# A change to a kernel

A Trainium2 kernel in raw Bass. Each change is traced through the code before it is run; then its result is given, and at the end why.

## The inputs

The reference program's inputs, by name, type and shape:

~~~text
x: float32 [16, 512, 128]
adj: float32 [512, 512]
L0_gnn_alpha_train: float32 [512]
L0_gnn_w: float32 [128, 128]
L0_gnn_d: float32 [128]
L0_gnn_fc_in_w: float32 [128, 128]
L0_gnn_fc_in_b: float32 [128]
L1_gnn_node_vec1: float32 [512, 10]
L1_gnn_node_vec2: float32 [10, 512]
L1_gnn_W: float32 [896, 128]
L1_gnn_b: float32 [128]
~~~

## The kernel

This version passes the check below. Parts that the changes do not touch are left out, as marked.

~~~python
import concourse.bass as bass
from concourse import mybir
from contextlib import ExitStack
from math import comb
def graph_resnorm_kernel(nc, x, xT, adj, alpha, wT, dvec, fcw, bin_, nv1T, nv2, W, bout, out):
    F32 = mybir.dt.float32
    F32R = mybir.dt.float32r
    ALU = mybir.AluOpType
    ACT = mybir.ActivationFunctionType
    AX = mybir.AxisListType
    P = nc.NUM_PARTITIONS
    B, N, D = x.shape
    NT = N // P
    GB = 4
    G = B // GB
    RANK = nv1T.shape[0]
    STEPS = 8
    DT = 1.0 / STEPS
    EPS = 1e-5
    I3 = J3 = 3
    NP5 = 5
    PW = 3 * D
    NV = 4
    ctx = ExitStack()
    with ctx:
        def sb(name, shape, dt=F32):
            return ctx.enter_context(nc.sbuf_tensor(name, shape, dt))
        def pb(name, shape, dt=F32):
            return ctx.enter_context(nc.psum_tensor(name, shape, dt))
        def sem(name):
            return ctx.enter_context(nc.semaphore(name))
        def f32(ap):
            return ap.bitcast(F32)
        ident = sb("ident", [P, P])
        identdt = sb("identdt", [P, P])
        TA = [[sb(f"A{k}T_{part}", [P, NT, N], F32R) for part in ("hi", "lo")] for k in (1, 2, 3)]
        RC = [sb(f"R_{part}", [P, I3, J3 * D], F32R) for part in ("hi", "lo")]
        WC = [sb(f"WP_{part}", [P, NP5 * D], F32R) for part in ("hi", "lo")]
        wp = sb("wp", [P, NP5, D])
        wp_more = sb("wp_more", [P, 2, D])
        bias_out = sb("bias_out", [P, 2, D])
        g_bias = sb("g_bias", [P, NT, D])
# ... lines 43 to 46 left out
        eps_c = sb("eps_c", [P, 1])
        x_in = sb("x_in", [P, GB, NT * D])
        xt_in = sb("xt_in", [P, GB, N])
        xs = [sb(f"x_{part}", [P, 2, NT, D], F32R) for part in ("hi", "lo")]
        yT = [[sb(f"y{i}T_{part}", [P, 2, N], F32R) for part in ("hi", "lo")] for i in range(I3)]
        Z0 = sb("Z0", [P, NT, GB, D])
        Z1 = sb("Z1", [P, NT, GB, D])
        Z2 = [sb(f"Z2_{part}", [P, NT, GB * D], F32R) for part in ("hi", "lo")]
        U = [sb(f"U_{part}", [P, NT, GB * D], F32R) for part in ("hi", "lo")]
        x2 = sb("x2", [P, NT, GB, D])
        x2T = [sb(f"x2T_{part}", [P, 2, GB, D], F32R) for part in ("hi", "lo")]
# ... lines 58 to 66 stand in the diff
        gcol = sb("gcol", [P, NT])
        ccol = sb("ccol", [P, NT])
        dcol = sb("dcol", [P, 2])
        wT_in = sb("wT_in", [P, D])
        wTs = sb("wTs", [P, D])
        fcw_in = sb("fcw_in", [P, D])
        b_in = sb("b_in", [P, 1])
        RF = sb("RF", [P, I3, J3, D])
# ... lines 75 to 77 left out
        Vs = [sb(f"V_{part}", [P, I3, NT, NV], F32R) for part in ("hi", "lo")]
# ... lines 79 to 86 left out
        adj_in = x2[:, :, :, :].rearrange("p t b d -> p t (b d)")
        A = Z0[:, :, :, :].rearrange("p t b d -> p t (b d)")
        As = U
        CP = Z1[:, :, :, :].rearrange("p t b d -> p (t b) d")[:, 0:STEPS + 1, :]
        relu = outb[:, 0, :, :].rearrange("p b d -> p (b d)")
        left = [pb(f"left{i}", [P, 512]) for i in range(2)]
        right = [pb(f"right{i}", [P, 512]) for i in range(2)]
# ... lines 94 to 102 stand in the diff
            sem, ("ident_step", "gate_exp", "gate_step", "d_step", "a_step"))
        a_high, a_low, at_turned, t_high, t_low, t_made = map(
            sem, ("a_high", "a_low", "at_turned", "t_high", "t_low", "t_made"))
        cp_made, cp_copied, fc_made, r_level, rc_high, rc_low = map(
            sem, ("cp_made", "cp_copied", "fc_made", "r_level", "rc_high", "rc_low"))
        q_made, q_scaled, q_turned, q_copied = map(sem, ("q_made", "q_scaled", "q_turned", "q_copied"))
# ... lines 109 to 116 left out
        xs_high, xs_low, xts_high, xts_low = map(sem, ("xs_high", "xs_low", "xts_high", "xts_low"))
        y_made, o1_made, o2_made, left_drained, yT_high = map(
            sem, ("y_made", "o1_made", "o2_made", "left_drained", "yT_high"))
        right_made, inner_mid, inner_base, inner_low = map(
            sem, ("right_made", "inner_mid", "inner_base", "inner_low"))
        u_high, u_low, base_full = map(sem, ("u_high", "u_low", "base_full"))
        ln1_stat, ln1_root, ln1_norm, x2_ready, turn_made, x2T_high, x2T_low = map(
# ... lines 124 to 161 stand in the diff
        def left_use(stage, g):
            if isinstance(g, int) and g == 0:
                return left_uses(FIRST).index(stage)
            per = len(left_uses(STEADY))
            order = LAST if isinstance(g, int) and g == G else STEADY
            return per * g + (left_uses(FIRST).__len__() - per + left_uses(order).index(stage))
        def left_bank(stage, g):
# ... lines 169 to 174 stand in the diff
            return pe.matmul(bank, weights[1], moving[0], start=False, stop=last)
        def run(engine, stages):
            for stage in FIRST:
                if stage[0] in stages:
                    stages[stage[0]](0, *stage[1:])
            with engine.Fori(1, G) as g:
                for stage in STEADY:
                    if stage[0] in stages:
                        stages[stage[0]](g, *stage[1:])
            for stage in LAST:
                if stage[0] in stages:
                    stages[stage[0]](G, *stage[1:])
# ... lines 187 to 191 left out
        def _(sp):
            def load(g, b):
                n = GB * g + b
                if not (isinstance(g, int) and g == 0):
                    sp.wait_ge(inner_base, NT * GB * g + NT * (b + 1 - GB))
                sp.dma_start(x_in[:, b, :], x_v[:, bass.ds(n, 1), :].squeeze(1)).then_inc(x_loaded[b], 16)
                sp.dma_start(xt_in[:, b, :], xT_v[:, bass.ds(n, 1), :].squeeze(1)).then_inc(xt_loaded[b], 16)
# ... lines 199 to 205 stand in the diff
                load(0, b)
            sp.dma_start(nv1_in[:, :, :], nv1T.rearrange("r (t p) -> r t p", t=NT)).then_inc(nv_loaded, 16)
            sp.dma_start(nv2_in[:, :], nv2).then_inc(nv_loaded, 16)
            w_rows = W.rearrange("(m d) e -> d m e", d=D)
            sp.dma_start(wp[:, 0:3, :], w_rows[:, 0:3, :]).then_inc(wp_loaded, 16)
            sp.dma_start(wp_more[:, :, :], w_rows[:, 3:5, :]).then_inc(wp_loaded, 16)
            sp.dma_start(wp[:, 3:5, :], w_rows[:, 5:7, :]).then_inc(wp_loaded, 16)
# ... lines 213 to 221 left out
                    store(h, u)
            for i in range(2):
                sp.wait_ge(slot_free[i], 16 * (1 + G * NT // 2))
        @block.scalar
# ... lines 226 to 254 stand in the diff
            def soft(g, t):
                act.wait_ge(zneg_done, t + 1)
                nc.scalar.activation(prob[:, 0, :], relu[:, :], ACT.Exp, bias=zneg[:, t:t + 1],
                                     accum_out=zsum[:, t:t + 1]).then_inc(z_exp, 1)
                act.wait_ge(zrec_done, t + 1)
                nc.scalar.activation(prob[:, 1, :], prob[:, 0, :], ACT.Copy, scale=zrec[:, t:t + 1],
                                     accum_out=a1[:, t:t + 1]).then_inc(a_done, 1)
            def wp_high(g):
                act.wait_ge(wp_step, 2)
                nc.scalar.activation(WC[0][:, :], wp[:, :, :].rearrange("p m d -> p (m d)"),
                                     ACT.Copy).then_inc(wc_high, 1)
            def split_x(g, b):
# ... lines 267 to 273 stand in the diff
                n = GB * g + b
                act.wait_ge(xt_loaded[b], 16 * g + 16)
                if not (isinstance(n, int) and n < 2):
                    act.wait_ge(right_made, NT * (n - 1))
# ... lines 278 to 284 stand in the diff
            def inner(g, b, t):
                at = NT * (GB * g + b) + t
                act.wait_ge(right_made, at + 1)
                bank = right[t % 2]
                nc.scalar.activation(Z2[0][:, t, b * D:(b + 1) * D], bank[:, 2 * D:3 * D],
                                     ACT.Copy)
                nc.scalar.activation(Z1[:, t, b, :], bank[:, D:2 * D], ACT.Copy).then_inc(inner_mid, 1)
            def outer1(g, t):
                act.wait_ge(left_drained, left_use(("O1", t), g) + 1)
                nc.scalar.activation(U[0][:, t, :], Z1[:, t, :, :].rearrange("p b d -> p (b d)"),
                                     ACT.Copy).then_inc(u_high, 1)
# ... lines 296 to 303 stand in the diff
                                            scale=ln["r"][:, u % 2, b:b + 1])
            def scale1(g, u):
                act.wait_ge(ln1_norm, NORM * (NT * (g - 1) + u + 1))
                for b in range(GB):
                    last = scale(LN[0], b, u, x2[:, u, b, :], x2[:, u, b, :])
                last.then_inc(x2_ready, 1)
            def turned(g, u):
# ... lines 311 to 314 left out
            def mix(g, u, half):
                at = 2 * (NT * (g - 1) + u) + half
# ... lines 317 to 319 left out
                for m, factor in enumerate((a1, a2)):
                    last = nc.scalar.activation(adapt[:, m, :, :], tail_v[:, :, m * D:(m + 1) * D],
                                                ACT.Copy, scale=factor[:, u:u + 1])
                last.then_inc(tail_taken, 1)
            def scale2(g, u):
                act.wait_ge(ln2_norm, NORM * (NT * (g - 1) + u + 1))
                act.wait_ge(slot_free[u % 2], 16 * (NT // 2 * (g - 1) + u // 2 + 1))
# ... lines 327 to 335 stand in the diff
            nc.gpsimd.memset(ident[:, :], 0.0).then_inc(ident_step, 1)
            nc.gpsimd.memset(eps_c[:, :], EPS).then_inc(ident_step, 1)
            pool.wait_ge(ident_step, 2)
            nc.gpsimd.affine_select(out=ident[:, :], in_=ident[:, :], compare_op=ALU.not_equal, fill=1.0,
                                    base=0, pattern=[[-1, P]], channel_multiplier=1).then_inc(ident_step, 1)
# ... lines 341 to 350 left out
            def split_x(g, b):
                n = GB * g + b
                pool.wait_ge(xs_high, n + 1)
                nc.gpsimd.tensor_tensor(xs[1][:, b % 2, :, :].rearrange("p t d -> p (t d)"), x_in[:, b, :],
                                        f32(xs[0][:, b % 2, :, :].rearrange("p t d -> p (t d)")),
                                        ALU.subtract).then_inc(xs_low, 1)
            def split_xT(g, b):
                n = GB * g + b
                pool.wait_ge(xts_high, n + 1)
                nc.gpsimd.tensor_tensor(yT[0][1][:, b % 2, :], xt_in[:, b, :], f32(yT[0][0][:, b % 2, :]),
                                        ALU.subtract).then_inc(xts_low, 1)
            def outer1(g, t):
# ... lines 363 to 376 stand in the diff
                pool.wait_ge(tail_taken, at + 1)
                nc.gpsimd.tensor_tensor(adapt[:, 0, :, :], adapt[:, 0, :, :], adapt[:, 1, :, :],
                                        ALU.add).then_inc(adapt_sum, 1)
                pool.wait_ge(adapt_sum, at + 1)
                pool.wait_ge(mixed, MIX * (at + 1))
                nc.gpsimd.tensor_tensor(r, r, adapt[:, 0, :, :], ALU.add).then_inc(res_full, 1)
            run(pool, {"W": mix, "wp": wp_low, "splitx": split_x, "splitxT": split_xT, "O1": outer1, "base": base})
# ... lines 384 to 389 stand in the diff
            dve.wait_ge(w_loaded, 16)
            v.tensor_scalar(wTs[:, :], wT_in[:, :], dcol[:, 1:2], DT, ALU.mult, ALU.mult).then_inc(d_step, 1)
            dve.wait_ge(gate_exp, 1)
            v.tensor_scalar(esum[:, :, 1], esum[:, :, 0], 1.0, None, ALU.add).then_inc(gate_step, 1)
            dve.wait_ge(gate_step, 1)
            v.reciprocal(esum[:, :, 2], esum[:, :, 1]).then_inc(gate_step, 1)
            dve.wait_ge(gate_step, 2)
# ... lines 397 to 450 stand in the diff
                dve.wait_ge(v_step, 3 * r + 2)
                v.tensor_tensor(Vs[1][:, r, :, :], V[:, :, NV * r:NV * r + NV], f32(Vs[0][:, r, :, :]),
                                ALU.subtract).then_inc(v_step, 1)
            def power3(g, mt):
                dve.wait_ge(t_high, 2 * NT + mt + 1)
                v.tensor_tensor(TA[2][1][:, mt, :], wide[:, mt % 2, :], f32(TA[2][0][:, mt, :]),
                                ALU.subtract).then_inc(t_low, 1)
                if mt == 0:
# ... lines 459 to 472 left out
                    for k in range(STEPS + 1):
                        src = turn[:, D + STEPS - k:D + STEPS - k + 1]
# ... lines 475 to 477 left out
            def vec(g, r):
                dve.wait_ge(v_made, r + 1)
                made = turn[:, 256 + 64 * r:256 + 64 * r + NT * NV].rearrange("p (t c) -> p t c", t=NT)
# ... lines 481 to 486 left out
            def vecT(g):
# ... lines 488 to 491 left out
            def bias_part(g):
                dve.wait_ge(gb_made, 1)
                v.tensor_copy(g_bias[:, :, :].rearrange("p t d -> p (t d)"), wide[:, 1, :]).then_inc(gb_copied, 1)
            def soft(g, t):
# ... lines 496 to 502 left out
                v.tensor_scalar(zneg[:, t:t + 1], zmax[:, t:t + 1], -1.0, None, ALU.mult).then_inc(zneg_done, 1)
                dve.wait_ge(z_exp, t + 1)
                v.reciprocal(zrec[:, t:t + 1], zsum[:, t:t + 1]).then_inc(zrec_done, 1)
            def coef(g):
                dve.wait_ge(bout_loaded, 16)
                dve.wait_ge(a_done, NT)
# ... lines 509 to 515 stand in the diff
            def inner(g, b, t):
                at = NT * (GB * g + b) + t
                bank = right[t % 2]
                dve.wait_ge(inner_mid, at + 1)
                v.tensor_tensor(Z0[:, t, b, :], bank[:, 0:D], x_in[:, b, t * D:(t + 1) * D],
                                ALU.add).then_inc(inner_base, 1)
                v.tensor_tensor(Z2[1][:, t, b * D:(b + 1) * D], bank[:, 2 * D:3 * D],
                                f32(Z2[0][:, t, b * D:(b + 1) * D]), ALU.subtract).then_inc(inner_low, 1)
            def outer1(g, t):
# ... lines 525 to 527 left out
                v.tensor_tensor(z1, left_bank(("O1", t), g)[:, :], z1, ALU.add).then_inc(left_drained, 1)
            def stats(ln, src, u, step, at):
                for b in range(GB):
# ... lines 531 to 561 stand in the diff
                dve.wait_ge(o2_made, q + 1)
                dve.wait_ge(base_full, q + 1)
                v.tensor_tensor(x2[:, u, :, :].rearrange("p b d -> p (b d)"), left_bank(("O2", u), g)[:, :],
                                Z0[:, u, :, :].rearrange("p b d -> p (b d)"), ALU.add).then_inc(left_drained, 1)
            def stat1(g, u):
                dve.wait_ge(left_drained, left_use(("O2", u), g) + 1)
                stats(LN[0], x2[:, u, :, :], u, ln1_stat, STAT * (NT * (g - 1) + u))
            def norm1(g, u):
# ... lines 570 to 572 left out
            def turned(g, u):
                dve.wait_ge(x2T_high, NT * (g - 1) + u + 1)
                v.tensor_tensor(x2T[1][:, u % 2, :, :].rearrange("p b d -> p (b d)"), turn[:, :],
                                f32(x2T[0][:, u % 2, :, :].rearrange("p b d -> p (b d)")),
                                ALU.subtract).then_inc(x2T_low, 1)
# ... lines 578 to 583 stand in the diff
                    dve.wait_ge(mixed, MIX * at + n)
                    v.scalar_tensor_tensor(r, wide[:, :, n * D:(n + 1) * D], factor[:, u:u + 1], r,
                                           ALU.mult, ALU.add).then_inc(mixed, 1)
            def stat2(g, u):
                q = NT * (g - 1) + u
                dve.wait_ge(res_full, 2 * (q + 1))
                stats(LN[1], res[:, u % 2, :, :], u, ln2_stat, STAT * q)
            def norm2(g, u):
# ... lines 592 to 598 stand in the diff
        @block.tensor
        def _(pe):
            pe.wait_ge(d_step, 2)
# ... lines 602 to 637 stand in the diff
                    pe.wait_ge(rc_high, 1)
                if mt >= 2:
                    pe.wait_ge(t_low, 2 * NT + mt - 1)
                power(3, mt, wide[:, mt % 2, :])
            def vec(g, r):
# ... lines 643 to 647 left out
                src, cols, mats = (1, 2, TA[0]) if r == 0 else (r - 1, NV, TA[2])
# ... lines 649 to 656 left out
            def vecT(g):
# ... lines 658 to 662 left out
            def bias_part(g):
# ... lines 664 to 668 left out
            def soft(g, t):
# ... lines 670 to 673 left out
                pe.matmul(tail[:, :], nv1_in[:, t, :], nv2_in[:, :], start=True, stop=True).then_inc(z_made, 1)
            def left_free(stage, g):
                use = left_use(stage, g)
                if isinstance(use, int) and use < 2:
                    return
                pe.wait_ge(left_drained, use - 1)
# ... lines 680 to 687 stand in the diff
                                     [a[:, kt, :] for a in TA[i - 1]], kt == 0, kt == NT - 1)
                    last.then_inc(y_made, 1)
                return stage
            def inner(g, b, t):
                at = NT * (GB * g + b) + t
# ... lines 693 to 695 left out
                if isinstance(g, int) and b == 0 and t == 0:
                    pe.wait_ge(rc_low, 1)
                if not (isinstance(at, int) and at < 2):
                    pe.wait_ge(inner_low, at - 1)
                for i in range(I3):
                    last = three(pe, right[t % 2][:, 0:J3 * D], [a[:, b % 2, t * P:(t + 1) * P] for a in yT[i]],
                                 [a[:, i, :] for a in RC], i == 0, i == I3 - 1)
# ... lines 703 to 714 stand in the diff
                    last.then_inc(made, 1)
                return stage
# ... lines 717 to 722 stand in the diff
            def mix(g, u, half):
                q = NT * (g - 1) + u
                pe.wait_ge(x2T_low, q + 1)
                if u or half:
                    pe.wait_ge(mixed, MIX * (2 * q + half))
                    pe.wait_ge(tail_taken, 2 * q + half)
                if u == 0 and half == 0:
                    pe.wait_ge(wc_low, 1)
                for t in range(2):
                    weights = [a[:, u % 2, 2 * half + t, :] for a in x2T]
# ... lines 733 to 739 stand in the diff
           L1_gnn_node_vec1, L1_gnn_node_vec2, L1_gnn_W, L1_gnn_b):
    import numpy as np
    import concourse.bacc as bacc
    from concourse.bass_utils import run_bass_kernel_spmd
    B, N, D = x.shape
    T = 4
# ... lines 746 to 770 left out
~~~

## The check

Each version is built for the chip and then run in the instruction-level simulator with its race detector on. The run must end, and the outputs must be finite and agree with the reference within bounds. A version can fail by a data race, a semaphore race, a deadlock, NaN or inf, wrong values, a read of memory that it has not written, or a refusal by the build. The simulator fills memory that was never written with NaN and refuses most reads of bytes that still belong to an earlier tile. The race detector takes semaphore waits and drains, with what follows from them, as order. Queue order serves between TensorE's matmuls and transposes, except in the row-tile case below; on another engine it does not order a compute instruction's write after an earlier compute instruction's read, whatever the distance. It also counts as data races, when nothing orders them, two engines on one PSUM bank and 32-partition quadrant, reads included; two matmuls from different row tiles of one tiling mode into one bank and quadrant; and two Pool instructions in which different Q7 cores both read or both write the same 16 partitions, the cores being counted from each operand's start partition. A wait on an engine's compute instruction covers its earlier compute instructions. Most reads of SBUF or PSUM bytes last written under another tensor's name are refused, padding included.

## Change 1, to the kernel above

~~~diff
--- before.py
+++ after.py
@@ -58,9 +58,8 @@
         res = sb("res", [P, 2, GB, D])
         adapt = sb("adapt", [P, 2, 2, D])
         outb = sb("outb", [P, 2, GB, D])
-        LN = [dict({"st": sb(f"st{l}", [P, 2, GB, 6])},
-                   **{name: sb(f"{name}{l}", [P, 2, GB]) for name in (
-                       "msum", "mdif", "m2", "mean", "within", "between", "ve", "sd", "r0", "q", "q2", "r", "nb")})
+        LN = [dict({"st": sb(f"st{l}", [P, 2, GB, 6]), "mv": sb(f"mv{l}", [P, 2, GB, 2])},
+                   **{name: sb(f"{name}{l}", [P, 2, GB]) for name in ("sd", "r0", "q", "q2", "r", "nb")})
               for l in (1, 2)]
         alpha_in = sb("alpha_in", [P, NT])
         esum = sb("esum", [P, NT, 4])
@@ -94,9 +93,11 @@
         turn = pb("turn", [P, 512])
         wide = pb("wide", [P, 2, 512])
         tail = pb("tail", [P, 512])
+        A2_BANKS = [right[0][:, :], right[1][:, :], wide[:, 0, :], wide[:, 1, :]]
         tail_v = tail[:, :].rearrange("p (t c) -> p t c", t=2)
-        adj_loaded, w_loaded, d_loaded, fcw_loaded, b_loaded = map(
-            sem, ("adj_loaded", "w_loaded", "d_loaded", "fcw_loaded", "b_loaded"))
+        adj_loaded = [sem(f"adj_loaded{t}") for t in range(NT)]
+        w_loaded, d_loaded, fcw_loaded, b_loaded = map(
+            sem, ("w_loaded", "d_loaded", "fcw_loaded", "b_loaded"))
         alpha_loaded, nv_loaded, wp_loaded, bout_loaded = map(
             sem, ("alpha_loaded", "nv_loaded", "wp_loaded", "bout_loaded"))
         ident_step, gate_exp, gate_step, d_step, a_step = map(
@@ -124,38 +125,43 @@
             sem, ("ln1_stat", "ln1_root", "ln1_norm", "x2_ready", "turn_made", "x2T_high", "x2T_low"))
         wide_made, mixed, tail_taken, adapt_sum, res_full, ln2_stat, ln2_root, ln2_norm, out_ready = map(
             sem, ("wide_made", "mixed", "tail_taken", "adapt_sum", "res_full", "ln2_stat", "ln2_root", "ln2_norm", "out_ready"))
+        stats_seen = sem("stats_seen")
         slot_free = [sem(f"slot_free{i}") for i in range(2)]
         MIX = 3
-        STAT = 4
+        STAT = 2
         NORM = 5
-        FIRST = [("splitx", 0), ("splitxT", 0), ("y1", 0), ("splitx", 1), ("y1", 1), ("y2", 0),
-                 ("splitxT", 1), ("y2", 1), ("splitx", 2), ("R", 0, 0), ("R", 0, 1), ("R", 0, 2),
-                 ("R", 0, 3), ("splitxT", 2), ("y1", 2), ("splitx", 3), ("y2", 2), ("A3", 0),
-                 ("A3", 1), ("R", 1, 0), ("R", 1, 1), ("A3", 2), ("R", 1, 2), ("A3", 3),
-                 ("R", 1, 3), ("splitxT", 3), ("y1", 3), ("vec", 0), ("y2", 3), ("soft", 0),
-                 ("R", 2, 0), ("vec", 1), ("R", 2, 1), ("soft", 1), ("R", 2, 2), ("vec", 2),
-                 ("R", 2, 3), ("soft", 2), ("R", 3, 0), ("vecT",), ("R", 3, 1), ("soft", 3),
-                 ("wp",), ("R", 3, 2), ("g_bias",), ("R", 3, 3), ("coef",), ("base",)]
+        FIRST = [("splitx", 0), ("AT",), ("C34",), ("A",), ("y1", 0), ("A2", 0), ("C58",),
+                 ("A2", 1), ("Rsum",), ("splitx", 1), ("splitxT", 0), ("A2", 2), ("A2", 3),
+                 ("y1", 1), ("FC",), ("RC",), ("y2", 0), ("splitxT", 1), ("y2", 1), ("splitx", 2),
+                 ("R", 0, 0), ("R", 0, 1), ("R", 0, 2), ("R", 0, 3), ("splitxT", 2), ("y1", 2),
+                 ("splitx", 3), ("y2", 2), ("A3", 0), ("A3", 1), ("R", 1, 0), ("R", 1, 1),
+                 ("A3", 2), ("R", 1, 2), ("A3", 3), ("R", 1, 3), ("splitxT", 3), ("y1", 3),
+                 ("vec", 0), ("y2", 3), ("soft", 0), ("R", 2, 0), ("vec", 1), ("R", 2, 1),
+                 ("soft", 1), ("R", 2, 2), ("vec", 2), ("R", 2, 3), ("soft", 2), ("wp",),
+                 ("R", 3, 0), ("vecT",), ("soft", 3), ("R", 3, 1), ("gbias",), ("R", 3, 2),
+                 ("base", 0), ("coef",), ("R", 3, 3), ("base", 1), ("base", 2), ("base", 3)]
         STEADY = [("splitx", 0), ("O1", 0), ("O1", 1), ("splitx", 1), ("y1", 0), ("O1", 2),
-                  ("O1", 3), ("splitxT", 0), ("y2", 0), ("y1", 1), ("splitx", 2), ("O2", 0),
-                  ("splitxT", 1), ("y2", 1), ("stat1", 0), ("splitx", 3), ("O2", 1), ("norm1", 0),
-                  ("stat1", 1), ("O2", 2), ("norm1", 1), ("T", 0), ("R", 0, 0), ("stat1", 2),
-                  ("W", 0, 0), ("O2", 3), ("norm1", 2), ("W", 0, 1), ("R", 0, 1), ("stat1", 3),
-                  ("T", 1), ("R", 0, 2), ("stat2", 0), ("W", 1, 0), ("R", 0, 3), ("norm1", 3),
-                  ("splitxT", 2), ("y1", 2), ("norm2", 0), ("W", 1, 1), ("scale2", 0), ("y2", 2),
-                  ("R", 1, 0), ("T", 2), ("R", 1, 1), ("stat2", 1), ("W", 2, 0), ("R", 1, 2),
-                  ("norm2", 1), ("R", 1, 3), ("scale2", 1), ("splitxT", 3), ("y1", 3),
-                  ("W", 2, 1), ("y2", 3), ("R", 2, 0), ("T", 3), ("R", 2, 1), ("stat2", 2),
-                  ("R", 2, 2), ("W", 3, 0), ("norm2", 2), ("R", 2, 3), ("R", 3, 0), ("scale2", 2),
-                  ("R", 3, 1), ("R", 3, 2), ("R", 3, 3), ("W", 3, 1), ("base",), ("stat2", 3),
-                  ("norm2", 3), ("scale2", 3)]
-        LAST = [("O1", 0), ("O1", 1), ("O1", 2), ("O1", 3), ("O2", 0), ("stat1", 0), ("O2", 1),
-                ("norm1", 0), ("stat1", 1), ("T", 0), ("O2", 2), ("norm1", 1), ("W", 0, 0),
-                ("stat1", 2), ("T", 1), ("W", 0, 1), ("O2", 3), ("norm1", 2), ("stat2", 0),
-                ("stat1", 3), ("W", 1, 0), ("norm2", 0), ("T", 2), ("scale2", 0), ("W", 1, 1),
-                ("norm1", 3), ("stat2", 1), ("W", 2, 0), ("norm2", 1), ("T", 3), ("scale2", 1),
-                ("W", 2, 1), ("stat2", 2), ("W", 3, 0), ("norm2", 2), ("W", 3, 1), ("scale2", 2),
-                ("stat2", 3), ("norm2", 3), ("scale2", 3)]
+                  ("O1", 3), ("splitxT", 0), ("y2", 0), ("y1", 1), ("splitx", 2), ("splitxT", 1),
+                  ("O2", 0), ("stat1", 0), ("norm1", 0), ("y2", 1), ("scale1", 0), ("O2", 1),
+                  ("stat1", 1), ("norm1", 1), ("R", 0, 0), ("T", 0), ("scale1", 1), ("O2", 2),
+                  ("splitx", 3), ("stat1", 2), ("norm1", 2), ("W", 0, 0), ("R", 0, 1),
+                  ("scale1", 2), ("R", 0, 2), ("W", 0, 1), ("T", 1), ("stat2", 0), ("O2", 3),
+                  ("stat1", 3), ("norm1", 3), ("W", 1, 0), ("norm2", 0), ("R", 0, 3),
+                  ("scale2", 0), ("splitxT", 2), ("y1", 2), ("W", 1, 1), ("T", 2), ("scale1", 3),
+                  ("stat2", 1), ("y2", 2), ("W", 2, 0), ("norm2", 1), ("R", 1, 0), ("scale2", 1),
+                  ("R", 1, 1), ("W", 2, 1), ("T", 3), ("R", 1, 2), ("stat2", 2), ("W", 3, 0),
+                  ("norm2", 2), ("R", 1, 3), ("scale2", 2), ("splitxT", 3), ("y1", 3), ("W", 3, 1),
+                  ("y2", 3), ("stat2", 3), ("norm2", 3), ("R", 2, 0), ("scale2", 3), ("R", 2, 1),
+                  ("R", 2, 2), ("R", 2, 3), ("R", 3, 0), ("R", 3, 1), ("base", 0), ("R", 3, 2),
+                  ("base", 1), ("R", 3, 3), ("base", 2), ("base", 3)]
+        LAST = [("O1", 0), ("O1", 1), ("O1", 2), ("O1", 3), ("O2", 0), ("stat1", 0), ("norm1", 0),
+                ("O2", 1), ("scale1", 0), ("stat1", 1), ("norm1", 1), ("T", 0), ("O2", 2),
+                ("scale1", 1), ("stat1", 2), ("norm1", 2), ("W", 0, 0), ("T", 1), ("scale1", 2),
+                ("W", 0, 1), ("O2", 3), ("stat1", 3), ("W", 1, 0), ("norm1", 3), ("stat2", 0),
+                ("norm2", 0), ("T", 2), ("scale1", 3), ("W", 1, 1), ("scale2", 0), ("T", 3),
+                ("stat2", 1), ("W", 2, 0), ("norm2", 1), ("scale2", 1), ("W", 2, 1), ("stat2", 2),
+                ("W", 3, 0), ("norm2", 2), ("W", 3, 1), ("scale2", 2), ("stat2", 3), ("norm2", 3),
+                ("scale2", 3)]
         LEFT = ("y1", "y2", "O1", "O2")
         def left_uses(order):
             return [s[:2] for s in order if s[0] in LEFT]
@@ -169,6 +175,10 @@
             order = FIRST if isinstance(g, int) and g == 0 else \
                 LAST if isinstance(g, int) and g == G else STEADY
             return left[left_uses(order).index(stage) % 2]
+        def y_use(i, b, g):
+            order = FIRST if isinstance(g, int) and g == 0 else STEADY
+            ys = [s for s in order if s[0] in ("y1", "y2")]
+            return len(ys) * g + ys.index((f"y{i}", b))
         def three(pe, bank, weights, moving, first, last):
             pe.matmul(bank, weights[0], moving[0], start=first, stop=False)
             pe.matmul(bank, weights[0], moving[1], start=False, stop=False)
@@ -199,7 +209,9 @@
             def store(h, u):
                 sp.wait_ge(out_ready, NT * h + u + 1)
                 sp.dma_start(out_v[:, bass.ds(GB * h, GB), u, :], outb[:, u % 2, :, :]).then_inc(slot_free[u % 2], 16)
-            sp.dma_start(adj_in, adj.rearrange("(p t) m -> p t m", t=NT)).then_inc(adj_loaded, 16)
+            sp.dma_start(alpha_in[:, :], alpha.rearrange("(p t) -> p t", t=NT)).then_inc(alpha_loaded, 16)
+            for t in range(NT):
+                sp.dma_start(adj_in[:, t, :], adj.rearrange("(p t) m -> p t m", t=NT)[:, t, :]).then_inc(adj_loaded[t], 16)
             sp.dma_start(fcw_in[:, :], fcw).then_inc(fcw_loaded, 16)
             sp.dma_start(b_in[:, :], bin_.rearrange("(p a) -> p a", a=1)).then_inc(b_loaded, 16)
             for b in range(GB):
@@ -226,29 +238,32 @@
         def _(act):
             for dst, src, loaded in (
                     (wT_in[:, :], wT, w_loaded),
-                    (dcol[:, 0:1], dvec.rearrange("(p a) -> p a", a=1), d_loaded),
-                    (alpha_in[:, :], alpha.rearrange("(p t) -> p t", t=NT), alpha_loaded)):
+                    (dcol[:, 0:1], dvec.rearrange("(p a) -> p a", a=1), d_loaded)):
                 act.dma_start(dst, src).then_inc(loaded, 16)
             act.wait_ge(alpha_loaded, 16)
             nc.scalar.activation(esum[:, :, 0], alpha_in[:, :], ACT.Exp, scale=-1.0).then_inc(gate_exp, 1)
-            for n, (lo, hi, src) in enumerate(((1, 2, turn[:, 0:D]), (2, 3, turn[:, D:2 * D]),
-                                               (3, 5, turn[:, 2 * D:4 * D]), (5, 9, tail[:, :]))):
-                act.wait_ge(cp_made, n + 1)
+            def power_of_c(n, lo, hi, src):
+                act.wait_ge(cp_made, n)
                 nc.scalar.activation(CP[:, lo:hi, :].rearrange("p k d -> p (k d)"), src,
                                      ACT.Copy).then_inc(cp_copied, 1)
-            act.wait_ge(a_step, 2)
-            nc.scalar.activation(As[0][:, :, :], A, ACT.Copy).then_inc(a_high, 1)
+            power_of_c(1, 1, 2, turn[:, 0:D])
+            power_of_c(2, 2, 3, turn[:, D:2 * D])
+            def a_split(g):
+                for t in range(NT):
+                    nc.scalar.activation(As[0][:, t, :], A[:, t, :], ACT.Copy).then_inc(a_high, 1)
             def power_high(k, mt, bank):
                 nc.scalar.activation(TA[k - 1][0][:, mt, :], bank, ACT.Copy).then_inc(t_high, 1)
-            for mt in range(NT):
-                act.wait_ge(at_turned, mt + 1)
-                power_high(1, mt, (left + right)[mt][:, :])
-            for mt in range(NT):
+            def a_turned(g):
+                for mt in range(NT):
+                    act.wait_ge(at_turned, mt + 1)
+                    power_high(1, mt, (left + right)[mt][:, :])
+            def power2(g, mt):
                 act.wait_ge(t_made, mt + 1)
-                power_high(2, mt, (left + right)[mt][:, :])
-            act.wait_ge(r_level, STEPS + 1)
-            nc.scalar.activation(RC[0][:, :, :], RF[:, :, :, :].rearrange("p i j d -> p i (j d)"),
-                                 ACT.Copy).then_inc(rc_high, 1)
+                power_high(2, mt, A2_BANKS[mt])
+            def r_high(g):
+                act.wait_ge(r_level, STEPS + 1)
+                nc.scalar.activation(RC[0][:, :, :], RF[:, :, :, :].rearrange("p i j d -> p i (j d)"),
+                                     ACT.Copy).then_inc(rc_high, 1)
             def power3(g, mt):
                 act.wait_ge(t_made, NT + mt + 1)
                 power_high(3, mt, wide[:, mt % 2, :])
@@ -267,7 +282,7 @@
                 n = GB * g + b
                 act.wait_ge(x_loaded[b], 16 * g + 16)
                 if not (isinstance(n, int) and n < 2):
-                    act.wait_ge(y_made, 2 * n - 2)
+                    act.wait_ge(y_made, y_use(2, b - 2, g) + 1 if b >= 2 else 2 * n - 2)
                 nc.scalar.activation(xs[0][:, b % 2, :, :].rearrange("p t d -> p (t d)"), x_in[:, b, :],
                                      ACT.Copy).then_inc(xs_high, 1)
             def split_xT(g, b):
@@ -278,7 +293,7 @@
                 nc.scalar.activation(yT[0][0][:, b % 2, :], xt_in[:, b, :], ACT.Copy).then_inc(xts_high, 1)
             def y_high(i):
                 def stage(g, b):
-                    act.wait_ge(y_made, 2 * (GB * g + b) + i)
+                    act.wait_ge(y_made, y_use(i, b, g) + 1)
                     nc.scalar.activation(yT[i][0][:, b % 2, :], left_bank((f"y{i}", b), g)[:, :],
                                          ACT.Copy).then_inc(yT_high, 1)
                 return stage
@@ -296,8 +311,8 @@
             def root(ln, stat, made):
                 def stage(g, u):
                     act.wait_ge(stat, STAT * (NT * (g - 1) + u + 1))
-                    nc.scalar.activation(ln["sd"][:, u % 2, :], ln["ve"][:, u % 2, :],
-                                         ACT.Sqrt).then_inc(made, 1)
+                    nc.scalar.activation(ln["sd"][:, u % 2, :], ln["mv"][:, u % 2, :, 1], ACT.Sqrt,
+                                         bias=eps_c[:, :]).then_inc(made, 1)
                 return stage
             def scale(ln, b, u, dst, src):
                 return nc.scalar.activation(dst, src, ACT.Identity, bias=ln["nb"][:, u % 2, b:b + 1],
@@ -327,9 +342,12 @@
                 for b in range(GB):
                     last = scale(LN[1], b, u, outb[:, u % 2, b, :], res[:, u % 2, b, :])
                 last.then_inc(out_ready, 1)
-            run(act, {"A3": power3, "soft": soft, "wp": wp_high, "splitx": split_x, "splitxT": split_xT,
+            run(act, {"AT": a_turned, "A": a_split, "A2": power2, "RC": r_high,
+                      "C34": lambda g: power_of_c(3, 3, 5, turn[:, 2 * D:4 * D]),
+                      "C58": lambda g: power_of_c(4, 5, 9, tail[:, :]),
+                      "A3": power3, "soft": soft, "wp": wp_high, "splitx": split_x, "splitxT": split_xT,
                       "y1": y_high(1), "y2": y_high(2), "R": inner, "O1": outer1,
-                      "stat1": root(LN[0], ln1_stat, ln1_root), "norm1": scale1, "T": turned, "W": mix,
+                      "stat1": root(LN[0], ln1_stat, ln1_root), "scale1": scale1, "T": turned, "W": mix,
                       "stat2": root(LN[1], ln2_stat, ln2_root), "scale2": scale2})
         @block.gpsimd
         def _(pool):
@@ -363,14 +381,13 @@
                 pool.wait_ge(u_high, NT * (g - 1) + t + 1)
                 nc.gpsimd.tensor_tensor(U[1][:, t, :], Z1[:, t, :, :].rearrange("p b d -> p (b d)"),
                                         f32(U[0][:, t, :]), ALU.subtract).then_inc(u_low, 1)
-            def base(g):
+            def base(g, t):
                 if isinstance(g, int):
                     pool.wait_ge(gb_copied, 1)
-                pool.wait_ge(inner_base, NT * GB * (g + 1))
-                for t in range(NT):
-                    nc.gpsimd.tensor_tensor(
-                        Z0[:, t, :, :], Z0[:, t, :, :],
-                        g_bias[:, t, :].unsqueeze(1).to_broadcast([P, GB, D]), ALU.add).then_inc(base_full, 1)
+                pool.wait_ge(inner_base, NT * (GB * g + GB - 1) + t + 1)
+                nc.gpsimd.tensor_tensor(
+                    Z0[:, t, :, :], Z0[:, t, :, :],
+                    g_bias[:, t, :].unsqueeze(1).to_broadcast([P, GB, D]), ALU.add).then_inc(base_full, 1)
             def mix(g, u, half):
                 at = 2 * (NT * (g - 1) + u) + half
                 r = res[:, u % 2, 2 * half:2 * half + 2, :]
@@ -384,6 +401,9 @@
         @block.vector
         def _(dve):
             v = nc.vector
+            dve.wait_ge(ident_step, 3)
+            v.tensor_scalar(CP[:, 0, :], ident[:, :], 1.0, None, ALU.mult).then_inc(cp_copied, 1)
+            v.tensor_scalar(identdt[:, :], ident[:, :], DT, None, ALU.mult).then_inc(r_level, 1)
             dve.wait_ge(d_loaded, 16)
             v.tensor_scalar(dcol[:, 1:2], dcol[:, 0:1], 0.0, 1.0, ALU.max, ALU.min).then_inc(d_step, 1)
             dve.wait_ge(d_step, 1)
@@ -397,54 +417,57 @@
             v.tensor_scalar(gcol[:, :], esum[:, :, 2], 0.5 * DT, None, ALU.mult).then_inc(gate_step, 1)
             v.tensor_scalar(ccol[:, :], esum[:, :, 2], -0.5 * DT, 1.0 - DT, ALU.mult, ALU.add).then_inc(gate_step, 1)
             dve.wait_ge(gate_step, 4)
-            dve.wait_ge(adj_loaded, 16)
             for t in range(NT):
+                dve.wait_ge(adj_loaded[t], 16)
                 last = v.tensor_scalar(A[:, t, :].rearrange("p (b a) -> p b a", b=NT),
                                        adj_in[:, t, :].rearrange("p (a b) -> p b a", b=NT),
                                        gcol[:, t:t + 1], None, ALU.mult)
             last.then_inc(a_step, 1)
             dve.wait_ge(a_step, 1)
-            dve.wait_ge(ident_step, 3)
             for t in range(NT):
                 last = v.scalar_tensor_tensor(A[:, t, t * P:(t + 1) * P], ident[:, :], ccol[:, t:t + 1],
                                               A[:, t, t * P:(t + 1) * P], ALU.mult, ALU.add)
             last.then_inc(a_step, 1)
-            v.tensor_scalar(CP[:, 0, :], ident[:, :], 1.0, None, ALU.mult).then_inc(cp_copied, 1)
-            v.tensor_scalar(identdt[:, :], ident[:, :], DT, None, ALU.mult).then_inc(r_level, 1)
-            dve.wait_ge(a_high, 1)
-            v.tensor_tensor(As[1][:, :, :], A, f32(As[0][:, :, :]), ALU.subtract).then_inc(a_low, 1)
-            for mt in range(NT):
-                dve.wait_ge(t_high, mt + 1)
-                v.tensor_tensor(TA[0][1][:, mt, :], (left + right)[mt][:, :], f32(TA[0][0][:, mt, :]),
+            def a_turned(g):
+                for mt in range(NT):
+                    dve.wait_ge(t_high, mt + 1)
+                    v.tensor_tensor(TA[0][1][:, mt, :], (left + right)[mt][:, :], f32(TA[0][0][:, mt, :]),
+                                    ALU.subtract).then_inc(t_low, 1)
+            def a_split(g):
+                for t in range(NT):
+                    dve.wait_ge(a_high, t + 1)
+                    v.tensor_tensor(As[1][:, t, :], A[:, t, :], f32(As[0][:, t, :]),
+                                    ALU.subtract).then_inc(a_low, 1)
+            def power2(g, mt):
+                dve.wait_ge(t_high, NT + mt + 1)
+                v.tensor_tensor(TA[1][1][:, mt, :], A2_BANKS[mt], f32(TA[1][0][:, mt, :]),
                                 ALU.subtract).then_inc(t_low, 1)
-            dve.wait_ge(cp_copied, 5)
-            for p in range(1, STEPS):
-                dve.wait_ge(r_level, p)
-                for k in range(STEPS - p):
+            def r_sum(g):
+                dve.wait_ge(cp_copied, 5)
+                for p in range(1, STEPS):
+                    dve.wait_ge(r_level, p)
+                    for k in range(STEPS - p):
+                        acc = RF[:, k % I3, k // I3, :]
+                        last = v.scalar_tensor_tensor(acc, CP[:, p, :], DT * comb(k + p, k),
+                                                      identdt[:, :] if p == 1 else acc, ALU.mult, ALU.add)
+                    last.then_inc(r_level, 1)
+            def r_all(g):
+                dve.wait_ge(r_level, STEPS)
+                dve.wait_ge(fc_made, 3)
+                dve.wait_ge(q_made, 1)
+                for k in range(STEPS + 1):
+                    p = STEPS - k
                     acc = RF[:, k % I3, k // I3, :]
-                    last = v.scalar_tensor_tensor(acc, CP[:, p, :], DT * comb(k + p, k),
-                                                  identdt[:, :] if p == 1 else acc, ALU.mult, ALU.add)
+                    fc = wide[:, p // 4, (p % 4) * D:(p % 4 + 1) * D] if p < STEPS else turn[:, 0:D]
+                    if k == STEPS:
+                        last = v.tensor_copy(acc, fc)
+                    else:
+                        last = v.scalar_tensor_tensor(acc, fc, float(comb(STEPS, k)),
+                                                      acc if k < STEPS - 1 else identdt[:, :], ALU.mult, ALU.add)
                 last.then_inc(r_level, 1)
-            dve.wait_ge(r_level, STEPS)
-            dve.wait_ge(fc_made, 3)
-            dve.wait_ge(q_made, 1)
-            for k in range(STEPS + 1):
-                p = STEPS - k
-                acc = RF[:, k % I3, k // I3, :]
-                fc = wide[:, p // 4, (p % 4) * D:(p % 4 + 1) * D] if p < STEPS else turn[:, 0:D]
-                if k == STEPS:
-                    last = v.tensor_copy(acc, fc)
-                else:
-                    last = v.scalar_tensor_tensor(acc, fc, float(comb(STEPS, k)),
-                                                  acc if k < STEPS - 1 else identdt[:, :], ALU.mult, ALU.add)
-            last.then_inc(r_level, 1)
-            for mt in range(NT):
-                dve.wait_ge(t_high, NT + mt + 1)
-                v.tensor_tensor(TA[1][1][:, mt, :], (left + right)[mt][:, :], f32(TA[1][0][:, mt, :]),
-                                ALU.subtract).then_inc(t_low, 1)
-            dve.wait_ge(rc_high, 1)
-            v.tensor_tensor(RC[1][:, :, :], RF[:, :, :, :].rearrange("p i j d -> p i (j d)"),
-                            f32(RC[0][:, :, :]), ALU.subtract).then_inc(rc_low, 1)
+                dve.wait_ge(rc_high, 1)
+                v.tensor_tensor(RC[1][:, :, :], RF[:, :, :, :].rearrange("p i j d -> p i (j d)"),
+                                f32(RC[0][:, :, :]), ALU.subtract).then_inc(rc_low, 1)
             def vec_split(r):
                 dve.wait_ge(v_step, 3 * r + 1)
                 v.tensor_copy(Vs[0][:, r, :, :], V[:, :, NV * r:NV * r + NV]).then_inc(v_step, 1)
@@ -509,7 +532,7 @@
                 v.tensor_tensor(a2[:, :], a1[:, :], a1[:, :], ALU.mult).then_inc(coef_done, 1)
             def y_low(i):
                 def stage(g, b):
-                    dve.wait_ge(yT_high, 2 * (GB * g + b) + i)
+                    dve.wait_ge(yT_high, y_use(i, b, g) + 1)
                     v.tensor_tensor(yT[i][1][:, b % 2, :], left_bank((f"y{i}", b), g)[:, :],
                                     f32(yT[i][0][:, b % 2, :]), ALU.subtract).then_inc(left_drained, 1)
                 return stage
@@ -531,31 +554,23 @@
                     last = v.bn_stats(ln["st"][:, u % 2, b, :], src[:, b, :])
                 last.then_inc(step, 1)
                 dve.wait_ge(step, at + 1)
-                s, st = u % 2, ln["st"][:, u % 2, :, :]
-                v.tensor_tensor(ln["msum"][:, s, :], st[:, :, 1], st[:, :, 4], ALU.add)
-                v.tensor_tensor(ln["mdif"][:, s, :], st[:, :, 1], st[:, :, 4], ALU.subtract)
-                v.tensor_tensor(ln["m2"][:, s, :], st[:, :, 2], st[:, :, 5], ALU.add).then_inc(step, 1)
-                dve.wait_ge(step, at + 2)
-                v.tensor_scalar(ln["mean"][:, s, :], ln["msum"][:, s, :], 0.5, None, ALU.mult)
-                v.tensor_scalar(ln["within"][:, s, :], ln["m2"][:, s, :], 1.0 / D, EPS, ALU.mult, ALU.add)
-                v.scalar_tensor_tensor(ln["between"][:, s, :], ln["mdif"][:, s, :], 0.25, ln["mdif"][:, s, :],
-                                       ALU.mult, ALU.mult).then_inc(step, 1)
-                dve.wait_ge(step, at + 3)
-                v.tensor_tensor(ln["ve"][:, s, :], ln["within"][:, s, :], ln["between"][:, s, :],
-                                ALU.add).then_inc(step, 1)
+                dve.sem_inc(stats_seen)
+                for b in range(GB):
+                    last = v.bn_aggr(ln["mv"][:, u % 2, b, :], ln["st"][:, u % 2, b, :])
+                last.then_inc(step, 1)
             def rsqrt(ln, u, step, at):
                 s = u % 2
-                v.reciprocal(ln["r0"][:, s, :], ln["sd"][:, s, :]).then_inc(step, 1)
+                r0, q, mv = ln["r0"][:, s, :], ln["q"][:, s, :], ln["mv"][:, s, :, :]
+                v.reciprocal(r0, ln["sd"][:, s, :]).then_inc(step, 1)
                 dve.wait_ge(step, at + 1)
-                v.tensor_tensor(ln["q"][:, s, :], ln["r0"][:, s, :], ln["r0"][:, s, :], ALU.mult).then_inc(step, 1)
+                v.scalar_tensor_tensor(q, mv[:, :, 1], EPS, r0, ALU.add, ALU.mult).then_inc(step, 1)
                 dve.wait_ge(step, at + 2)
-                v.scalar_tensor_tensor(ln["q2"][:, s, :], ln["q"][:, s, :], -0.5, ln["ve"][:, s, :],
-                                       ALU.mult, ALU.mult).then_inc(step, 1)
+                v.scalar_tensor_tensor(ln["q2"][:, s, :], q, -0.5, r0, ALU.mult, ALU.mult).then_inc(step, 1)
                 dve.wait_ge(step, at + 3)
-                v.scalar_tensor_tensor(ln["r"][:, s, :], ln["q2"][:, s, :], 1.5, ln["r0"][:, s, :],
+                v.scalar_tensor_tensor(ln["r"][:, s, :], ln["q2"][:, s, :], 1.5, r0,
                                        ALU.add, ALU.mult).then_inc(step, 1)
                 dve.wait_ge(step, at + 4)
-                v.scalar_tensor_tensor(ln["nb"][:, s, :], ln["mean"][:, s, :], -1.0, ln["r"][:, s, :],
+                v.scalar_tensor_tensor(ln["nb"][:, s, :], mv[:, :, 0], -1.0, ln["r"][:, s, :],
                                        ALU.mult, ALU.mult).then_inc(step, 1)
             def outer2(g, u):
                 q = NT * (g - 1) + u
@@ -578,6 +593,8 @@
             def mix(g, u, half):
                 at = 2 * (NT * (g - 1) + u) + half
                 r = res[:, u % 2, 2 * half:2 * half + 2, :]
+                if u >= 2 and half == 0:
+                    dve.wait_ge(out_ready, NT * (g - 1) + u - 1)
                 dve.wait_ge(wide_made, at + 1)
                 v.tensor_tensor(r, wide[:, :, 0:D], bias_out[:, :, :], ALU.add).then_inc(mixed, 1)
                 for n, factor in ((1, s1), (2, s2)):
@@ -592,7 +609,8 @@
                 q = NT * (g - 1) + u
                 dve.wait_ge(ln2_root, q + 1)
                 rsqrt(LN[1], u, ln2_norm, NORM * q)
-            run(dve, {"A3": power3, "vec": vec, "vecT": vecT, "g_bias": bias_part, "soft": soft,
+            run(dve, {"AT": a_turned, "A": a_split, "A2": power2, "Rsum": r_sum, "RC": r_all,
+                      "A3": power3, "vec": vec, "vecT": vecT, "gbias": bias_part, "soft": soft,
                       "coef": coef, "y1": y_low(1), "y2": y_low(2), "R": inner, "O1": outer1,
                       "O2": outer2, "stat1": stat1, "norm1": norm1, "T": turned, "W": mix,
                       "stat2": stat2, "norm2": norm2})
@@ -602,36 +620,41 @@
             pe.matmul(turn[:, 0:D], wTs[:, :], wT_in[:, :], start=True, stop=True).then_inc(cp_made, 1)
             pe.wait_ge(cp_copied, 2)
             pe.matmul(turn[:, D:2 * D], CP[:, 1, :], CP[:, 1, :], start=True, stop=True).then_inc(cp_made, 1)
-            pe.wait_ge(cp_copied, 3)
-            pe.matmul(turn[:, 2 * D:4 * D], CP[:, 2, :], CP[:, 1:3, :].rearrange("p k d -> p (k d)"),
-                      start=True, stop=True).then_inc(cp_made, 1)
-            pe.wait_ge(cp_copied, 4)
-            pe.matmul(tail[:, :], CP[:, 4, :], CP[:, 1:5, :].rearrange("p k d -> p (k d)"),
-                      start=True, stop=True).then_inc(cp_made, 1)
-            pe.wait_ge(a_step, 2)
-            for mt in range(NT):
-                for t in range(NT):
-                    last = pe.transpose((left + right)[mt][:, t * P:(t + 1) * P],
-                                        A[:, t, mt * P:(mt + 1) * P], ident[:, :])
-                last.then_inc(at_turned, 1)
-            pe.wait_ge(cp_copied, 5)
-            pe.wait_ge(fcw_loaded, 16)
-            for lo, hi, bank in ((0, 4, wide[:, 0, :]), (4, 8, wide[:, 1, :]), (8, 9, turn[:, 0:D])):
-                pe.matmul(bank, fcw_in[:, :], CP[:, lo:hi, :].rearrange("p k d -> p (k d)"),
-                          start=True, stop=True).then_inc(fc_made, 1)
-            pe.wait_ge(b_loaded, 16)
-            for p in range(STEPS + 1):
-                last = pe.matmul(turn[:, D + p:D + p + 1], CP[:, p, :], b_in[:, :], start=True, stop=True)
-            last.then_inc(q_made, 1)
+            def c34(g):
+                pe.wait_ge(cp_copied, 3)
+                pe.matmul(turn[:, 2 * D:4 * D], CP[:, 2, :], CP[:, 1:3, :].rearrange("p k d -> p (k d)"),
+                          start=True, stop=True).then_inc(cp_made, 1)
+            def c58(g):
+                pe.wait_ge(cp_copied, 4)
+                pe.matmul(tail[:, :], CP[:, 4, :], CP[:, 1:5, :].rearrange("p k d -> p (k d)"),
+                          start=True, stop=True).then_inc(cp_made, 1)
+            def a_turned(g):
+                pe.wait_ge(a_step, 2)
+                for mt in range(NT):
+                    for t in range(NT):
+                        last = pe.transpose((left + right)[mt][:, t * P:(t + 1) * P],
+                                            A[:, t, mt * P:(mt + 1) * P], ident[:, :])
+                    last.then_inc(at_turned, 1)
+            def fc(g):
+                pe.wait_ge(cp_copied, 5)
+                pe.wait_ge(fcw_loaded, 16)
+                pe.wait_ge(t_low, 2 * NT)
+                for lo, hi, bank in ((0, 4, wide[:, 0, :]), (4, 8, wide[:, 1, :]), (8, 9, turn[:, 0:D])):
+                    pe.matmul(bank, fcw_in[:, :], CP[:, lo:hi, :].rearrange("p k d -> p (k d)"),
+                              start=True, stop=True).then_inc(fc_made, 1)
+                pe.wait_ge(b_loaded, 16)
+                for p in range(STEPS + 1):
+                    last = pe.matmul(turn[:, D + p:D + p + 1], CP[:, p, :], b_in[:, :], start=True, stop=True)
+                last.then_inc(q_made, 1)
             def power(k, mt, bank):
                 for kt in range(NT):
+                    if k == 2 and mt == 0:
+                        pe.wait_ge(a_low, kt + 1)
                     last = three(pe, bank, [a[:, kt, mt * P:(mt + 1) * P] for a in As],
                                  [a[:, kt, :] for a in TA[k - 2]], kt == 0, kt == NT - 1)
                 last.then_inc(t_made, 1)
-            pe.wait_ge(a_low, 1)
-            pe.wait_ge(t_low, NT)
-            for mt in range(NT):
-                power(2, mt, (left + right)[mt][:, :])
+            def power2(g, mt):
+                power(2, mt, A2_BANKS[mt])
             def power3(g, mt):
                 if mt == 0:
                     pe.wait_ge(t_low, 2 * NT)
@@ -680,8 +703,8 @@
             def y(i):
                 def stage(g, b):
                     pe.wait_ge(xs_low, GB * g + b + 1)
-                    if isinstance(g, int) and b < 2:
-                        pe.wait_ge(t_low, NT + b + 1 if i == 1 else 2 * NT)
+                    if isinstance(g, int) and b == 0:
+                        pe.wait_ge(t_low, NT * i)
                     left_free((f"y{i}", b), g)
                     for kt in range(NT):
                         last = three(pe, left_bank((f"y{i}", b), g)[:, :], [a[:, b % 2, kt, :] for a in xs],
@@ -703,12 +726,12 @@
                 last.then_inc(right_made, 1)
             def outer(moving, made, name):
                 def stage(g, t):
-                    if name == "O1":
-                        pe.wait_ge(inner_low, NT * GB * g)
-                    else:
-                        pe.wait_ge(u_low, NT * g)
                     left_free((name, t), g)
                     for kt in range(NT):
+                        if t == 0 and name == "O1":
+                            pe.wait_ge(inner_low, NT * (GB * g - 1) + kt + 1)
+                        if t == 0 and name == "O2":
+                            pe.wait_ge(u_low, NT * (g - 1) + kt + 1)
                         last = three(pe, left_bank((name, t), g)[:, :],
                                      [a[:, kt, t * P:(t + 1) * P] for a in TA[2]],
                                      [a[:, kt, :] for a in moving], kt == 0, kt == NT - 1)
@@ -717,6 +740,8 @@
             def turned(g, u):
                 q = NT * (g - 1) + u
                 pe.wait_ge(x2_ready, q + 1)
+                if u:
+                    pe.wait_ge(x2T_low, q)
                 for b in range(GB):
                     last = pe.transpose(turn[:, b * P:(b + 1) * P], x2[:, u, b, :], ident[:, :])
                 last.then_inc(turn_made, 1)
@@ -733,7 +758,8 @@
                     three(pe, wide[:, t, 0:PW], weights, [a[:, 0:PW] for a in WC], True, True)
                     last = three(pe, tail_v[:, t, :], weights, [a[:, PW:NP5 * D] for a in WC], True, True)
                 last.then_inc(wide_made, 1)
-            run(pe, {"A3": power3, "vec": vec, "vecT": vecT, "g_bias": bias_part, "soft": soft,
+            run(pe, {"C34": c34, "C58": c58, "AT": a_turned, "FC": fc, "A2": power2,
+                     "A3": power3, "vec": vec, "vecT": vecT, "gbias": bias_part, "soft": soft,
                      "y1": y(1), "y2": y(2), "R": inner, "O1": outer(Z2, o1_made, "O1"),
                      "O2": outer(U, o2_made, "O2"), "T": turned, "W": mix})
 def kernel(x, adj, L0_gnn_alpha_train, L0_gnn_w, L0_gnn_d, L0_gnn_fc_in_w, L0_gnn_fc_in_b,
~~~

### Trace

1. The hunks, in order:
   - LN tiles: `mv` [P,2,GB,2] replaces seven small tiles.
   - `A2_BANKS` is right[0], right[1], wide[0], wide[1]. `adj_loaded` becomes four semaphores.
   - `stats_seen` is added and STAT goes 4 to 2. FIRST, STEADY and LAST are reordered and gain setup stages.
   - `y_use` is added. SP loads alpha and four adj pieces.
   - ACT: setup becomes stages, `split_x` and `y_high` use `y_use`, root takes `mv` with bias `eps_c`, and `scale1` gets its own key.
   - Pool: `base(g, t)`. DVE: CP[0] and identdt come early, setup is staged, `bn_aggr` is used, rsqrt is rewritten, and mix waits `out_ready`.
   - PE: setup is staged, power 2 has per-kt `a_low` waits, `y` has a new `t_low` wait, outer has per-kt waits, and `turned` waits `x2T_low`.

2. Start of setup. DVE writes CP[0] and identdt after `ident_step` 3. `cp_copied` has two incrementers. Can another increment meet PE's wait for 2? ACT's second copy needs `cp_made` 2, which follows that wait, so 2 means DVE's CP[0] plus ACT's CP[1]. Values 3, 4 and 5 are serial through `cp_made`. No semaphore race.

3. Adjacency. Each `adj_in[:, t, :]` DMA has its own semaphore, and DVE waits 16 on each before reading. The diagonal update waits `a_step` 1. ACT `a_split` has lost its `a_step` wait. Does it read A too early? On ACT, stage AT precedes A and waits `at_turned` up to 4; PE sends that only after `a_step` 2. Ordered.

4. Banks in FIRST. AT fills left0, left1, right0, right1. PE then runs C34, y1 0, A2 0. y1 0 waits `t_low` NT*1 = 4, so all four banks are drained and TA[0] is complete. A2 0 into right[0] therefore needs no wait of its own. Its kt loop waits `a_low` 1..4, one increment per t from DVE. A2 2 and A2 3 use wide. FC overwrites wide only after `t_low` 8. R(0,0) into right[0] waits `rc_low` 1, which DVE sends after all A2 drains. y2 0 waits `t_low` 8 for TA[1].

5. Turn and tail. C34 waits `cp_copied` 3, so turn D:2D has been read. C58 fills tail and ACT copies it as the fourth power. FC writes turn 0:D after `cp_copied` 5. `r_all` reads turn after `q_made`. Rsum comes after C58 in FIRST and waits 5. Each wait refers to the same or an earlier stage, so setup closes no cycle.

6. Aliases. Z1 holds CP and Z0 holds A. ACT's first R writes Z1. DVE's reads of CP in `r_sum` precede `rc_low`, which precedes right_made 1. Z0's overwrite follows the same chain through `inner_mid`. U holds As; its overwrite at O1 follows A3 on PE. All closed.

7. y counts. FIRST's order is y1 0, y1 1, y2 0, y2 1, y1 2, y2 2, y1 3, y2 3. y2 0 has index 2, so split_x 2 waits `y_made` 3; split_x 3 waits 4. In a steady trip the order is y1, y2 per b. For g=1, b=0 the other branch gives 2*4-2 = 6, the count after y2 2 of FIRST; b=1 gives 8, after y2 3. Both free the right xs slot. `y_high` and `y_low` use index plus 1, and both semaphores count in the same order.

8. Left banks. FIRST has 8 uses, STEADY 16, LAST 8. `left_use` is 16g-8+index, and index parity picks the bank; offsets are even, so alternation holds across groups. y1 0 and y1 1 (uses 0 and 1) skip `left_free`, but step 4 drained both banks.

9. yT slots. y1 2 follows R(0,3) and y1 3 follows R(1,3) in all lists. ACT's write waits on a PE instruction later than those reads. splitxT 3 waits `right_made` 4*(n-1), met by R(1,3), placed earlier.

10. O1 per kt. The wait is `NT * (GB * g - 1) + kt + 1`; g=1, kt=0 gives 13, the increment of b=3, t=0 of group 0, and kt=3 gives 16. O2 waits `u_low` 1..4. Both at t=0 cover later t by TensorE order.

11. Base. `NT * (GB * g + GB - 1) + t + 1` for g=0 is 13..16. base 0 stands after R(3,2) and needs R(3,0); base 3 follows R(3,3). O2(g,u) waits `base_full` q+1, matching one increment per t. Does R(0,t) overwrite Z0 before O2(t) has read it on the same DVE? stat1(t) waits `left_drained` for O2(t) and precedes R(0,t) for all four t, including stat1 3 before R(0,3). Ordered.

12. Statistics. bn_stats raises step to 2q+1, and bn_aggr raises it to 2q+2; root waits 2(q+1). Writes of st and mv at u against reads at u-2: stats(u-1) waits past aggr(u-2), and norm(u-1)'s first wait, 5(q-1)+1, covers all five operations of norm(u-2). Every list puts norm(u-1) before stat(u) for LN1: STEADY has norm1 1 before stat1 2, norm1 2 before stat1 3. For LN2 likewise, and the previous group's last norm is covered by the next norm 0 before stat 1. `sd` at u is written by ACT after scale(u-2), which waited the norm.

13. `dve.sem_inc(stats_seen)` sits between the wait and `bn_aggr`. Could it defeat the wait? The sequencer passes the wait first, then bn_aggr is issued later in order. Nothing waits on `stats_seen`, so it is harmless. That it and this call are accepted rests on the builder; a small doubt stays.

14. Arithmetic. sd = sqrt(var+EPS) with `eps_c` memset by Pool long before, ordered through `ident_step` 3. q=(var+EPS)*r0, q2=-0.5*q*r0, r=(q2+1.5)*r0, nb=-mean*r. This is the same Newton step. Values hold.

15. r and nb reuse. norm1(2) on DVE overwrites what scale1(0) reads. T 0 on DVE waits `x2T_high`, sent by ACT after scale1 0, and stands before norm1 2; T 1 stands before norm1 3, also in LAST. norm2(2) follows W(2,0), which waits `out_ready` NT*(g-1)+1, after scale2 0. norm2(3) follows W(3,0) with +2. Next group's norm2 0 follows a `x2T_high` from ACT after scale2 3.

16. res. W(2,0) overwrites slot 0: the same `out_ready` wait covers scale2(0) and stat2(0). scale2 0 precedes W(2,0) and scale2 1 precedes W(3,0) in both lists, so that wait cannot cycle on stage order. scale2 also needs stores on SP; the SP loop lines are left out. The printed dependencies show loads needing R of earlier data only, giving no cycle.

17. turn and x2T. T(u) waits `x2T_low` q for u>0; for g>1 T(0) follows W(3,*), whose wait covers the last drain. T 2 follows W(0,1) and T 3 follows W(1,1) even in LAST, so x2T slots are free. PE's wide and tail reuse at W(g,0,0) is covered by `x2T_low` from DVE and `x2T_high` from ACT behind the old mixes.

18. Nothing printed gives a fault. The riskiest new accesses are the `res` rewrite at u=2, closed by `dve.wait_ge(out_ready, NT * (g - 1) + u - 1)`, and A2 into right[0], closed by `pe.wait_ge(t_low, NT * i)` in y1 0. Residual risk lies in the acceptance of bn_aggr and in unprinted waits under the new order. The forecast is a pass.

Verdict before the run: it passes the check (chance of passing: 83 in 100).

### Result

The version passed the check.

## Why change 1 passed

A near version failed with a data race:

~~~text
PsumBankConflict: PSUM bank conflict (core 0): PE WRITE(turn) and the earlier DVE READ(turn) both use PSUM bank 4, partitions 0-31, and nothing orders them: the earlier instruction is DVE instruction #779 and engine PE is only synchronized with DVE instructions through #773.
Prior Instruction I-1964 : DVE TensorTensor wait:S[x2T_high]>=15 out=[dt.float32r@x2T_lo_set:[[1024, 128], [1, 512]]] in=[dt.float32@turn_set:[[512, 128], [1, 512]], dt.float32@x2T_hi_set:[[1024, 128], [1, 512]]] op=AluOpType.subtract  update:S[x2T_low]++1
[cut]
~~~

From that version to this one:

~~~diff
--- before.py
+++ after.py
@@ -741,4 +741,6 @@
                 q = NT * (g - 1) + u
                 pe.wait_ge(x2_ready, q + 1)
+                if u:
+                    pe.wait_ge(x2T_low, q)
                 for b in range(GB):
                     last = pe.transpose(turn[:, b * P:(b + 1) * P], x2[:, u, b, :], ident[:, :])
~~~

The new LAST order makes `turn` the tight spot. It runs `("T", 2)`, `("scale1", 3)`, `("W", 1, 1)`, `("scale2", 0)`, `("T", 3)`, and only later `("W", 2, 0)`. The last `x2T_low` wait that PE meets in mix before `T` 3 covers u=1, not the DVE subtract for u=2. `x2_ready` does not help: on DVE, `norm1` 3 stands before `T` 2, so `scale1` 3 can finish while that subtract still reads `turn`.

The added `pe.wait_ge(x2T_low, q)` orders the next transposes after it. The near version lacked it. Its message shows the DVE subtract at `S[x2T_high]>=15`, so q=14, g=4, u=2, unordered with a PE write of `turn`. That write is the transpose of u=3 in LAST: it is PE's next write of `turn`, and STEADY puts `("W", 2, 0)` before `("T", 3)`.

In the earlier passing kernel both lists had `("W", 2, 0)` before `("T", 3)`, and mix's `pe.wait_ge(x2T_low, q + 1)` protected the bank. The message and the PSUM page agree on the deciding rule: two engines must not touch one bank and quadrant unordered. The page describes a collision as a hardware error. The near version on a chip: not run.

The trace in hindsight. The forecast was right. Step 17 decided it, with "T(u) waits `x2T_low` q for u>0", though it did not say that LAST alone needs that wait, for u=3. Step 5 is false at "ACT copies it as the fourth power": `power_of_c(4, 5, 9, tail[:, :])` is the fourth copy and holds powers 5 to 8. Step 1 is false in saying that STEADY and LAST gain setup stages: only FIRST does, while they gain `scale1` stages, and STEADY has `base` split per t. The other recounted numbers stand, such as 6 and 8 in step 7 and 13 to 16 in steps 10 and 11. The pass settles the doubt in step 13 about the build accepting `bn_aggr` and, for this run, the left-out lines that step 16 rested on.

To carry over. When a stage list is reordered, check for each reused PSUM bank which wait orders the second drainer's read before the next write, in every list including the tail, since a wait inside another stage may have been the only protection.
